# Interleaving the last two ternary feed-forward half-sequences at the end of the step schedule

A Trainium2 kernel in raw Bass, reviewed for correctness before it was run.

## The reference

~~~python
import numpy as np
import jax
import jax.numpy as jnp
def _softmax(x, axis=-1):
    return jax.nn.softmax(x, axis=axis)
def _gelu(x):
    return jax.nn.gelu(x, approximate=True)
def _silu(x):
    return jax.nn.silu(x)
def _sigmoid(x):
    return jax.nn.sigmoid(x)
def _layernorm(x, axis=-1, eps=1e-05):
    m = jnp.mean(x, axis=axis, keepdims=True)
    v = jnp.var(x, axis=axis, keepdims=True)
    return (x - m) / jnp.sqrt(v + eps)
def _scatter_add(tgt, idx, src, axis=0):
    return tgt.at[idx].add(src)
def _segment_sum(src, seg, n):
    return jax.ops.segment_sum(src, seg, n)
kernel_name = 'mk_seq_preln_d2_jaxref_r8_acc0ea'
def setup_inputs(seed: int=0):
    np.random.seed(seed)
    _w = jnp.asarray
    def _L0_attn_setup():
        import jax, jax.numpy as jnp
        import numpy as np
        key = jax.random.key(seed)
        ks = jax.random.split(key, 8)
        B, T, D = (4, 512, 128)
        d_inner, dt_rank, d_state = (256, 64, 16)
        s = 0.02
        f32 = jnp.float32
        return {'x': jax.random.normal(ks[0], (B, T, D), f32), 'in_proj_w': jax.random.normal(ks[1], (2 * d_inner, D), f32) * s, 'conv_w': jax.random.normal(ks[2], (d_inner, 1, 3), f32) * s, 'conv_b': jnp.zeros((d_inner,), f32), 'x_proj_w': jax.random.normal(ks[3], (dt_rank + 2 * d_state, d_inner), f32) * s, 'dt_proj_w': jax.random.normal(ks[4], (d_inner, dt_rank), f32) * s, 'dt_proj_b': jnp.zeros((d_inner,), f32), 'D_param': jnp.ones((d_inner,), f32), 'out_proj_w': jax.random.normal(ks[5], (D, d_inner), f32) * s}
    _L0_attn_in = _L0_attn_setup()
    def _L0_ffn_setup():
        import jax, jax.numpy as jnp
        import numpy as np
        BLOCK = 16
        _GRID = jnp.array([0.0, 0.5, 1.0, 1.5, 2.0, 3.0, 4.0, 6.0], dtype=jnp.float32)
        _MID = jnp.array([0.25, 0.75, 1.25, 1.75, 2.5, 3.5, 5.0], dtype=jnp.float32)
        def fp4_quant_dequant(x):
            shape = x.shape
            xb = x.reshape(shape[:-1] + (shape[-1] // BLOCK, BLOCK))
            scale = jnp.max(jnp.abs(xb), axis=-1, keepdims=True) / 6.0
            scale = jnp.maximum(scale, jnp.float32(1e-12))
            xn = xb / scale
            idx = jnp.searchsorted(_MID, jnp.abs(xn))
            q = _GRID[idx] * jnp.sign(xn) * scale
            return q.reshape(shape)
        def fp4_linear(x, w):
            xq = fp4_quant_dequant(x)
            wq = fp4_quant_dequant(w)
            return jnp.einsum('bsk,nk->bsn', xq, wq)
        key = jax.random.key(seed)
        k1, k2, k3, k4 = jax.random.split(key, 4)
        H, I = (128, 352)
        x = jax.random.normal(k1, (4, 512, H), dtype=jnp.float32)
        w_gate = jax.random.normal(k2, (I, H), dtype=jnp.float32) * 0.02
        w_up = jax.random.normal(k3, (I, H), dtype=jnp.float32) * 0.02
        w_down = jax.random.normal(k4, (H, I), dtype=jnp.float32) * 0.02
        return {'x': x, 'w_gate': w_gate, 'w_up': w_up, 'w_down': w_down}
    _L0_ffn_in = _L0_ffn_setup()
    def _L1_attn_setup():
        import jax, jax.numpy as jnp
        import numpy as np
        import math
        D_MODEL, D_C, D_R, NH = (128, 128, 32, 16)
        HD = D_MODEL // NH
        B, T = (2, 256)
        def _rope_tables(T, d_R):
            inv_freq = 1.0 / 10000.0 ** (jnp.arange(0, d_R, 2, dtype=jnp.float32) / d_R)
            t = jnp.arange(T, dtype=jnp.float32)
            freqs = jnp.outer(t, inv_freq)
            return (jnp.cos(freqs), jnp.sin(freqs))
        def _rotary_apply(x, cos, sin):
            d = x.shape[-1]
            x1, x2 = (x[..., :d // 2], x[..., d // 2:])
            return jnp.concatenate([x1 * cos - x2 * sin, x2 * cos + x1 * sin], axis=-1)
        key = jax.random.key(seed)
        ks = jax.random.split(key, 8)
        s = lambda fan_in: 1.0 / math.sqrt(fan_in)
        return {'x': jax.random.normal(ks[0], (B, T, D_MODEL), jnp.float32), 'W_kv_down': jax.random.normal(ks[1], (D_MODEL, D_C), jnp.float32) * s(D_MODEL), 'W_k_up': jax.random.normal(ks[2], (D_C, D_MODEL), jnp.float32) * s(D_C), 'W_v_up': jax.random.normal(ks[3], (D_C, D_MODEL), jnp.float32) * s(D_C), 'W_q': jax.random.normal(ks[4], (D_MODEL, D_MODEL), jnp.float32) * s(D_MODEL), 'W_q_rope': jax.random.normal(ks[5], (D_MODEL, D_R), jnp.float32) * s(D_MODEL), 'W_k_rope': jax.random.normal(ks[6], (D_C, D_R), jnp.float32) * s(D_C), 'W_o': jax.random.normal(ks[7], (D_MODEL, D_MODEL), jnp.float32) * s(D_MODEL)}
    _L1_attn_in = _L1_attn_setup()
    def _L1_ffn_setup():
        import jax, jax.numpy as jnp
        import numpy as np
        EPS = 1e-08
        def _ternary_linear(x, w):
            alpha = jnp.mean(jnp.abs(w))
            w_t = jnp.sign(w) * (jnp.abs(w) > 0.5 * alpha).astype(w.dtype)
            w_q = w + jax.lax.stop_gradient(w_t - w)
            d = x.shape[-1]
            rms = jnp.sqrt(jnp.sum(x * x, axis=-1, keepdims=True)) / jnp.sqrt(jnp.asarray(d, x.dtype))
            x_norm = x / (rms + EPS)
            return jnp.einsum('bsd,fd->bsf', x_norm, w_q)
        key = jax.random.key(seed)
        k1, k2, k3 = jax.random.split(key, 3)
        d_model, d_ff = (128, 512)
        B, S = (4, 512)
        x = jax.random.normal(k1, (B, S, d_model), dtype=jnp.float32)
        w_up = jax.random.normal(k2, (d_ff, d_model), dtype=jnp.float32) * 0.02
        w_down = jax.random.normal(k3, (d_model, d_ff), dtype=jnp.float32) * 0.02
        return {'x': x, 'w_up': w_up, 'w_down': w_down}
    _L1_ffn_in = _L1_ffn_setup()
    _d = {'L0_attn_x': _L0_attn_in['x'], 'L0_attn_in_proj_w': _L0_attn_in['in_proj_w'], 'L0_attn_conv_w': _L0_attn_in['conv_w'], 'L0_attn_conv_b': _L0_attn_in['conv_b'], 'L0_attn_x_proj_w': _L0_attn_in['x_proj_w'], 'L0_attn_dt_proj_w': _L0_attn_in['dt_proj_w'], 'L0_attn_dt_proj_b': _L0_attn_in['dt_proj_b'], 'L0_attn_D_param': _L0_attn_in['D_param'], 'L0_attn_out_proj_w': _L0_attn_in['out_proj_w'], 'L0_ffn_w_gate': _L0_ffn_in['w_gate'], 'L0_ffn_w_up': _L0_ffn_in['w_up'], 'L0_ffn_w_down': _L0_ffn_in['w_down'], 'L1_attn_W_kv_down': _L1_attn_in['W_kv_down'], 'L1_attn_W_k_up': _L1_attn_in['W_k_up'], 'L1_attn_W_v_up': _L1_attn_in['W_v_up'], 'L1_attn_W_q': _L1_attn_in['W_q'], 'L1_attn_W_q_rope': _L1_attn_in['W_q_rope'], 'L1_attn_W_k_rope': _L1_attn_in['W_k_rope'], 'L1_attn_W_o': _L1_attn_in['W_o'], 'L1_ffn_w_up': _L1_ffn_in['w_up'], 'L1_ffn_w_down': _L1_ffn_in['w_down']}
    _x0 = _d['L0_attn_x']
    _d['L0_attn_x'] = jax.random.normal(jax.random.fold_in(jax.random.key(seed), 1), (2, 1024, 128), dtype=_x0.dtype)
    del _x0
    return _d
def reference(L0_attn_x, L0_attn_in_proj_w, L0_attn_conv_w, L0_attn_conv_b, L0_attn_x_proj_w, L0_attn_dt_proj_w, L0_attn_dt_proj_b, L0_attn_D_param, L0_attn_out_proj_w, L0_ffn_w_gate, L0_ffn_w_up, L0_ffn_w_down, L1_attn_W_kv_down, L1_attn_W_k_up, L1_attn_W_v_up, L1_attn_W_q, L1_attn_W_q_rope, L1_attn_W_k_rope, L1_attn_W_o, L1_ffn_w_up, L1_ffn_w_down):
    def _L0_attn_ref(x, in_proj_w, conv_w, conv_b, x_proj_w, dt_proj_w, dt_proj_b, D_param, out_proj_w):
        import jax, jax.numpy as jnp
        import numpy as np
        d_inner = conv_b.shape[0]
        dt_rank = dt_proj_w.shape[1]
        xz = jnp.einsum('btd,ed->bte', x, in_proj_w)
        xs, z = jnp.split(xz, 2, axis=-1)
        xc = jnp.transpose(xs, (0, 2, 1))
        xc = jax.lax.conv_general_dilated(xc, conv_w, window_strides=(1,), padding=[(1, 1)], dimension_numbers=('NCH', 'OIH', 'NCH'), feature_group_count=d_inner)
        xc = xc + conv_b[None, :, None]
        xs = jnp.transpose(xc, (0, 2, 1))
        x_dbl = jnp.einsum('btc,ec->bte', xs, x_proj_w)
        dt = jnp.einsum('btr,cr->btc', x_dbl[..., :dt_rank], dt_proj_w) + dt_proj_b
        gate = jax.nn.sigmoid(jnp.mean(dt, axis=-1))
        def step(h, inp):
            g, xt = inp
            h_new = g[:, None] * h + (1.0 - g[:, None]) * xt
            return (h_new, h_new)
        h0 = jnp.zeros_like(xs[:, 0])
        _, ys = jax.lax.scan(step, h0, (gate.T, jnp.transpose(xs, (1, 0, 2))))
        y = jnp.transpose(ys, (1, 0, 2))
        y = y * jax.nn.silu(z) + D_param * xs
        return jnp.einsum('btc,dc->btd', y, out_proj_w)
    def _L0_ffn_ref(x, w_gate, w_up, w_down):
        import jax, jax.numpy as jnp
        import numpy as np
        BLOCK = 16
        _GRID = jnp.array([0.0, 0.5, 1.0, 1.5, 2.0, 3.0, 4.0, 6.0], dtype=jnp.float32)
        _MID = jnp.array([0.25, 0.75, 1.25, 1.75, 2.5, 3.5, 5.0], dtype=jnp.float32)
        def fp4_quant_dequant(x):
            shape = x.shape
            xb = x.reshape(shape[:-1] + (shape[-1] // BLOCK, BLOCK))
            scale = jnp.max(jnp.abs(xb), axis=-1, keepdims=True) / 6.0
            scale = jnp.maximum(scale, jnp.float32(1e-12))
            xn = xb / scale
            idx = jnp.searchsorted(_MID, jnp.abs(xn))
            q = _GRID[idx] * jnp.sign(xn) * scale
            return q.reshape(shape)
        def fp4_linear(x, w):
            xq = fp4_quant_dequant(x)
            wq = fp4_quant_dequant(w)
            return jnp.einsum('bsk,nk->bsn', xq, wq)
        gate = fp4_linear(x, w_gate)
        y = fp4_linear(x, w_up)
        h = jax.nn.silu(gate) * y
        return fp4_linear(h, w_down)
    def _L1_attn_ref(x, W_kv_down, W_k_up, W_v_up, W_q, W_q_rope, W_k_rope, W_o):
        import jax, jax.numpy as jnp
        import numpy as np
        import math
        D_MODEL, D_C, D_R, NH = (128, 128, 32, 16)
        HD = D_MODEL // NH
        B, T = (2, 256)
        def _rope_tables(T, d_R):
            inv_freq = 1.0 / 10000.0 ** (jnp.arange(0, d_R, 2, dtype=jnp.float32) / d_R)
            t = jnp.arange(T, dtype=jnp.float32)
            freqs = jnp.outer(t, inv_freq)
            return (jnp.cos(freqs), jnp.sin(freqs))
        def _rotary_apply(x, cos, sin):
            d = x.shape[-1]
            x1, x2 = (x[..., :d // 2], x[..., d // 2:])
            return jnp.concatenate([x1 * cos - x2 * sin, x2 * cos + x1 * sin], axis=-1)
        Bb, Tt, _ = x.shape
        cos, sin = _rope_tables(Tt, D_R)
        cos = cos[None]
        sin = sin[None]
        c_kv = x @ W_kv_down
        k_rope = _rotary_apply(c_kv @ W_k_rope, cos, sin)
        k = (c_kv @ W_k_up).reshape(Bb, Tt, NH, HD)
        v = (c_kv @ W_v_up).reshape(Bb, Tt, NH, HD)
        q = (x @ W_q).reshape(Bb, Tt, NH, HD)
        q_rope = _rotary_apply(x @ W_q_rope, cos, sin)
        scale = math.sqrt(HD + D_R)
        scores = jnp.einsum('bqhd,bkhd->bhqk', q, k)
        scores = scores + jnp.einsum('bqr,bkr->bqk', q_rope, k_rope)[:, None]
        scores = scores / scale
        causal = jnp.triu(jnp.ones((Tt, Tt), dtype=bool), k=1)
        scores = jnp.where(causal[None, None], -jnp.inf, scores)
        w = jax.nn.softmax(scores, axis=-1)
        attn = jnp.einsum('bhqk,bkhd->bqhd', w, v).reshape(Bb, Tt, D_MODEL)
        return attn @ W_o
    def _L1_ffn_ref(x, w_up, w_down):
        import jax, jax.numpy as jnp
        import numpy as np
        EPS = 1e-08
        def _ternary_linear(x, w):
            alpha = jnp.mean(jnp.abs(w))
            w_t = jnp.sign(w) * (jnp.abs(w) > 0.5 * alpha).astype(w.dtype)
            w_q = w + jax.lax.stop_gradient(w_t - w)
            d = x.shape[-1]
            rms = jnp.sqrt(jnp.sum(x * x, axis=-1, keepdims=True)) / jnp.sqrt(jnp.asarray(d, x.dtype))
            x_norm = x / (rms + EPS)
            return jnp.einsum('bsd,fd->bsf', x_norm, w_q)
        h = jax.nn.gelu(_ternary_linear(x, w_up), approximate=False)
        return _ternary_linear(h, w_down)
    x = L0_attn_x
    x = x + _L0_attn_ref(_layernorm(x, axis=-1), L0_attn_in_proj_w, L0_attn_conv_w, L0_attn_conv_b, L0_attn_x_proj_w, L0_attn_dt_proj_w, L0_attn_dt_proj_b, L0_attn_D_param, L0_attn_out_proj_w)
    x = x + _L0_ffn_ref(_layernorm(x, axis=-1), L0_ffn_w_gate, L0_ffn_w_up, L0_ffn_w_down)
    x = x + _L1_attn_ref(_layernorm(x, axis=-1), L1_attn_W_kv_down, L1_attn_W_k_up, L1_attn_W_v_up, L1_attn_W_q, L1_attn_W_q_rope, L1_attn_W_k_rope, L1_attn_W_o)
    x = x + _L1_ffn_ref(_layernorm(x, axis=-1), L1_ffn_w_up, L1_ffn_w_down)
    return x
_drawn_inputs = setup_inputs
def setup_inputs(seed=0):
    import zlib
    import numpy as np
    out = dict(_drawn_inputs(seed))
    spreads = {'L0_attn_conv_b': (0.0, 0.1),
     'L0_attn_dt_proj_b': (0.0, 0.8),
     'L0_attn_D_param': (1.0, 0.6)}
    factors = {'L0_attn_in_proj_w': 8.0,
     'L0_attn_conv_w': 8.0,
     'L0_attn_x_proj_w': 8.0,
     'L0_attn_dt_proj_w': 8.0,
     'L0_ffn_w_gate': 5.682,
     'L0_ffn_w_up': 5.466,
     'L0_ffn_w_down': 5.494}
    for name, (base, spread) in spreads.items():
        noise = np.random.default_rng([zlib.crc32(name.encode()), seed]).standard_normal(out[name].shape)
        drawn = base * np.exp(spread * noise) if base else spread * noise
        out[name] = jnp.asarray(drawn.astype(out[name].dtype))
    for name, factor in factors.items():
        out[name] = (out[name] * factor).astype(out[name].dtype)
    return out
~~~

## The kernel before

This version passed the check below.

Parts that the change does not touch are left out, as marked.

~~~python
import math
from contextlib import ExitStack
import concourse.bass as bass
from concourse import mybir
from concourse.alu_op_type import AluOpType as ALU
ACT = mybir.ActivationFunctionType
F32 = mybir.dt.float32
F16 = mybir.dt.float16
BF16 = mybir.dt.bfloat16
I32 = mybir.dt.int32
AX = mybir.AxisListType.X
P = 128
BANK = 512
BLOCK = 16
LN_EPS = 1e-5
RMS_EPS = 1e-8
MASKED = -1e30
ROUND = 1.5 * 2.0 ** 22
EXPONENT = 0x7F800000
ROPE, HD, NH, GH = 32, 8, 16, 4
SCORE_BANKS, MAX_BANKS, VALUE_BANK, SIDE_BANKS = (0, 1, 2), (3, 4), 5, (6, 7)
SUM_BANK = 7
def attention_pieces(tiles):
    half = tiles // 2
    out = []
    for lo in (0, half):
        for kt in range(lo + half):
            first = max(kt, lo)
            out.append((kt, first * P, (lo + half - first) * P, lo // half))
    return out
def score_units(pieces):
    return [(p, list(range(h, h + BANK // w)))
            for p, (_, _, w, _) in enumerate(pieces) for h in range(0, GH, BANK // w)]
def maximum_units(tiles):
    out = []
    half = tiles // 2
    for part in (0, 1):
        for qt in range(half * part, tiles):
            first = half * P * part
            keys = min((qt + 1) * P - first, half * P)
            per = BANK // keys
            out += [(qt, list(range(h, h + per)), first, keys, part) for h in range(0, GH, per)]
    return out
def front_steps(b, tiles, cts):
    C = (0, 1)
    out = [("stats", "A", b, c) for c in C]
    for c in C:
        out += [("norm", "A", b, c), ("turn", "A", b, c)]
    if b == 0:
        out += [("mixer_weights",)]
    for ct in range(cts):
        out += [("xs", b, ct, c) for c in C]
    out += [("conv", b, ct) for ct in range(cts)]
    out += [("z", b, ct, c) for ct in range(cts) for c in C]
    out += [("logit", b, c) for c in C]
    if b == 0:
        out += [("fp4_quant", n) for n in range(3)]
    out += [("drive", b, ct) for ct in range(cts)]
    out += [("scan", b, ct) for ct in range(cts)]
    out += [("glu", b, ct) for ct in range(cts)]
    if b == 0:
        out += [("fp4_turn", n) for n in range(3)]
    out += [("skip", b, ct) for ct in range(cts)]
    out += [("mix", b, c) for c in C]
    out += [("stats", "B", b, c) for c in C]
    for c in C:
        out += [("norm", "B", b, c), ("qx", b, c, 0), ("qx", b, c, 1), ("turn", "B", b, c)]
    for j in range(tiles // 2 + 1):
        if j < tiles // 2:
            out += [("gu", b, 2 * j), ("gu", b, 2 * j + 1), ("qh", b, j, 0)]
        if j:
            out += [("hq", b, 2 * j - 2), ("hq", b, 2 * j - 1)]
        if j < tiles // 2:
            out += [("qh", b, j, 1)]
        if j:
            out += [("down", b, 2 * j - 2), ("down", b, 2 * j - 1)]
        if j < tiles // 2:
            out += [("qh", b, j, 2)]
    if b == 0:
        out += [("rope_weights",)]
    out += [("stats", "C", b, c) for c in C]
    for c in C:
        out += [("norm", "C", b, c), ("turn", "C", b, c)]
    for c in C:
        out += [("ckv", b, c), ("q", b, c), ("k", b, c), ("rope", b, c), ("rope_split", b, c), ("v", b, c)]
    return out
def ternary_weights():
    return [("ternary_alpha",)] + [("ternary_quant", k, part) for k in (0, 1) for part in (0, 1)]
def one_gelu(b, c):
    return (b, c) != (1, 1)
def ternary_steps(b, c, tiles):
    half = range(c * tiles // 2, (c + 1) * tiles // 2)
    out = [("stats", "D", b, c), ("norm", "D", b, c), ("rms", b, c), ("rescale", b, c), ("turn", "D", b, c)]
    if one_gelu(b, c):
        out += [("up", b, n) for n in half] + [("gelu", b, c)]
        for n in half:
            out += [("hidden", b, n)]
            if n > half[0]:
                out += [("down2", b, n - 1)]
        out += [("down2", b, half[-1])]
    else:
        for n in range(half[0], half[-1] + 3):
            if n in half:
                out += [("up", b, n)]
            if n - 1 in half:
                out += [("hidden", b, n - 1)]
            if n - 2 in half:
                out += [("down2", b, n - 2)]
    return out + [("finish", b, c)]
LENGTHS = dict(stats=12, norm=9, turn=8, xs=12, conv=23, z=12, logit=13, drive=12, scan=12, glu=12, skip=12, mix=10, attn_turn=8, attn_out=10, qx=16, gu=10,
               qh=16, hq=6, down=5, ckv=9, q=9, k=9, v=6, rope=14, rope_split=12, rms=8, rescale=8, ternary_alpha=14,
               ternary_quant=12, fp4_turn=6, rope_weights=2, up=8, gelu=20, hidden=8, down2=9, finish=10)
MAX_SPAN = (-0.08, 0.86)
MIXER_SPAN, FRONT_SPAN, TERNARY_SPAN, LAST_SPAN = (0, 0.8), (-1.35, -1.2), (0.4, -0.6), (-0.5, 0.0)
EARLY = 11
def spread(steps, first, end):
    total = sum(LENGTHS[s[0]] for s in steps)
    put, done = [], 0
    for s in steps:
        put.append((first + (end - first) * done / total, s))
        done += LENGTHS[s[0]]
    return put
def schedule(B, tiles, cts, groups, pieces, units, n_max):
    n = len(pieces)
    ends = [max(p for p in range(n) if pieces[p][3] == h) for h in (0, 1)]
    last = B * groups
    front = front_steps(0, tiles, cts)
    behind_mixer = front.index(("stats", "B", 0, 0))
    before, beside = front[:behind_mixer], front[behind_mixer:]
    second = front_steps(1, tiles, cts)
    cut = second.index(("stats", "B", 1, 0))
    both = spread(beside, 0, 1) + spread(second[:cut], *MIXER_SPAN)
    start = before + [v[1] for v in sorted(both, key=lambda v: v[0])]
    put = spread(second[cut:], FRONT_SPAN[0], groups + FRONT_SPAN[1])
    put += spread(ternary_weights() + ternary_steps(0, 0, tiles) + ternary_steps(0, 1, tiles), groups + TERNARY_SPAN[0], last + TERNARY_SPAN[1])
    size = 2 * len(units)
    for i in range(last):
        at = 0
        for p in range(n):
            mine = [u for u in range(len(units)) if units[u][0] == p]
            for u in mine:
                put.append((i + at / size, ("score", i, u)))
                at += 2
            after = [u for u in range(len(units)) if units[u][0] == p + 1]
            lag = i + (at + 2 * len(after) - 1) / size
            put.append((lag, ("weigh", i, p)))
            if p in ends:
                h = ends.index(p)
                put.append((lag, ("take", i, h)))
                if i * 2 + h < 2 * last - 1:
                    put.append((lag + 6 / size, ("ops", i, h)))
        for j in range(n_max):
            put.append((i - 1 + MAX_SPAN[0] + (MAX_SPAN[1] - MAX_SPAN[0]) * j / n_max, ("max", i, j)))
        put.append((i - 1 + MAX_SPAN[1] + 0.01, ("max_rows", i)))
    for b in range(B - 1):
        for part in (0, 1):
            put.append(((b + 1) * groups + 0.15 + 0.04 * part, ("attn_turn", b, part)))
            put.append(((b + 1) * groups + 0.18 + 0.04 * part, ("attn_out", b, part)))
    early = [("attn_turn", B - 1, 0), ("attn_out", B - 1, 0)] + ternary_steps(B - 1, 0, tiles)
    put += spread(early[:EARLY], last + LAST_SPAN[0], last + LAST_SPAN[1])
    tail = early[EARLY:]
    put.sort(key=lambda v: v[0])
    out = start + [v[1] for v in put]
    out.append(("ops", last - 1, 1))
    out += [("attn_turn", B - 1, 1), ("attn_out", B - 1, 1)] + tail + ternary_steps(B - 1, 1, tiles)
    return out
def filled_banks(step):
    if step[0] == "gu":
        return [step + (0,), step + (1,)]
    if step[0] == "mixer_weights":
        return [step + (n,) for n in range(4)]
    if step[0] == "ternary_quant":
        return [step] if step[2] else []
    single = ("turn", "xs", "z", "logit", "mix", "hq", "down", "ckv", "q", "k", "rope", "v", "up", "hidden", "fp4_turn",
              "ternary_alpha", "attn_turn", "attn_out")
    return [step] if step[0] in single else []
def place_banks(steps, B):
    last = max(n for n, s in enumerate(steps) if s[0] == "weigh")
    first = min(n for n, s in enumerate(steps) if s[0] == "max")
    ternary = [n for n, s in enumerate(steps) if s[0] == "ternary_alpha"][0]
    bank, k = {}, 0
    for n, s in enumerate(steps):
        for u in filled_banks(s):
            ring = tuple(range(8)) if n < first else SIDE_BANKS
            if n > ternary:
                ring = SIDE_BANKS[:1] if n < last else tuple(range(7))
            bank[u] = ring[k % len(ring)]
            k += 1
    return bank
def two_layer_program(nc, x_in, in_proj_w, conv_w, conv_b, x_proj_w, dt_proj_w, dt_proj_b, D_param,
                      out_proj_w, w_gate, w_up4, w_down4, W_kv_down, W_k_up, W_v_up, W_q, W_q_rope,
                      W_k_rope, W_o, w_up, w_down, rotary, out):
    B, T, D = x_in.shape
    TB = T // P
    TH = TB // 2
    E = in_proj_w.shape[0] // 2
    CT = E // P
    R = dt_proj_w.shape[1]
    NI = w_gate.shape[0]
    F = w_up.shape[0]
    FT = F // P
    SCALE = 1.0 / math.sqrt(HD + ROPE)
    G = NH // GH
    KR = 3 * ROPE + 3 * HD
    SLOTS = 3
    VS = HD + 1
    PIECES = attention_pieces(TB)
    SCORES = score_units(PIECES)
    MAXIMA = maximum_units(TB)
    NP, NS, NM = len(PIECES), len(SCORES), len(MAXIMA)
    STEPS = schedule(B, TB, CT, G, PIECES, SCORES, NM)
    BANKS = place_banks(STEPS, B)
    KPARTS = [(k, min(P, NI - k)) for k in range(0, NI, P)]
    scores_until = lambda p: sum(u[0] <= p for u in SCORES)
    half_end = [max(p for p in range(NP) if PIECES[p][3] == h) for h in (0, 1)]
    assert T == 2 * BANK and D == P and len(KPARTS) == 3
    def seq(stage, c):
        return 2 * "ABCD".index(stage) + c
    def scaled_seq(stage, c):
        return 2 * "BD".index(stage) + c + 1
    def slot_dmas(i):
        loads = [8 if g % G < SLOTS else 2 for g in range(i % SLOTS, i + 1, SLOTS)]
        return 16 * sum(loads)
    with ExitStack() as ctx:
        def sb(name, shape, dt=F32):
            return ctx.enter_context(nc.sbuf_tensor(name, shape, dt))
        def sem(name):
            return ctx.enter_context(nc.semaphore(name))
        bank = [ctx.enter_context(nc.psum_tensor(f"bank{i}", [P, BANK], F32)) for i in range(8)]
        x = sb("x", [P, B * TB, D])
        xn = [sb(f"xn{b}", [P, TB, D]) for b in range(B)]
        xT = [sb(f"xT{b}", [P, T]) for b in range(B)]
        ident = sb("ident", [P, P])
        identb = sb("identb", [P, P], BF16)
        mask_qk = sb("mask_qk", [P, P], BF16)
        mask_kq = sb("mask_kq", [P, P], BF16)
        zerob = sb("zerob", [P, P], BF16)
        zerof = sb("zerof", [P, P])
        meanmat = sb("meanmat", [P, P])
        onesmat = sb("onesmat", [P, P])
        half_neg = sb("half_neg", [P, TH])
        half_pos = sb("half_pos", [P, TH])
        probs = [sb(f"probs{i}", [P, GH, BANK]) for i in range(2)]
        raw = probs[0][:].rearrange("p h q -> p (h q)")
        in_raw = raw[:, 0:2 * E].rearrange("p (n d) -> p n d", d=D)
        out_raw = raw[:, 2 * E:3 * E]
        wgu_raw = raw[:, 3 * E:3 * E + 6 * D].rearrange("p (i n d) -> p i n d", i=2, d=D)
        wd_raw = raw[:, 3 * E + 6 * D:3 * E + 6 * D + NI]
        winT = sb("winT", [P, 2 * E])
        woutT = sb("woutT", [P, CT, D])
        cw = sb("cw", [P, CT, 3])
        cb = sb("cb", [P, CT])
        dpar = sb("dpar", [P, CT])
        dtb = sb("dtb", [P, CT])
        dtw = sb("dtw", [P, CT, R])
        xpw = sb("xpw", [R, E])
        meanw = sb("meanw", [R, 1])
        gbias = sb("gbias", [P, 1])
        vrep = sb("vrep", [P, CT, P])
        xs = sb("xs", [P, CT, T + 2])
        xc = sb("xc", [P, CT, T])
        sz = sb("sz", [P, CT, T])
        gate = sb("gate", [P, T])
        drive = sb("drive", [P, CT, T])
        wguT = sb("wguT", [P, 2, NI])
        wdT = sb("wdT", [P, 3, D])
        QN = 2 * NI
        qa = sb("qa", [P, QN])
        qm = sb("qm", [P, QN])
        qr = sb("qr", [P, QN])
        bmax = sb("bmax", [P, QN // BLOCK])
        bscale = sb("bscale", [P, QN // BLOCK])
        binv = sb("binv", [P, QN // BLOCK])
        sgate = [sb(f"sgate{i}", [P, NI]) for i in range(2)]
        hprod = [sb(f"hprod{i}", [P, 2, NI]) for i in range(2)]
        hqT = [sb(f"hqT{i}", [P, 3, P]) for i in range(2)]
        wq = sb("wq", [P, D])
        wkd = sb("wkd", [P, D])
        wku = sb("wku", [P, D])
        wvu = sb("wvu", [P, D])
        wo = sb("wo", [P, D])
        wrope = sb("wrope", [P, 2, 2, ROPE])
        cossin = sb("cossin", [P, T])
        ckvT = sb("ckvT", [P, T])
        split = sb("split", [P, 4, T], F16)
        rsum = sb("rsum", [2 * ROPE, BANK])
        rot = sb("rot", [2 * ROPE, BANK])
        rsplit = [sb(f"rsplit{b}", [2 * ROPE, 2, T], F16) for b in range(B)]
        Qs = [sb(f"Qs{i}", [P, GH, T], F16) for i in range(SLOTS)]
        Ks = [sb(f"Ks{i}", [P, GH, T], F16) for i in range(SLOTS)]
        vaug = [sb(f"vaug{b}", [P, TB * NH * VS + 32]) for b in range(B)]
        mx = [sb(f"mx{i}", [P, GH, TB]) for i in range(2)]
        my = [sb(f"my{i}", [P, GH, TH]) for i in range(2)]
        negm = [sb(f"negm{i}", [GH * TB, P], F16) for i in range(2)]
        oT = [sb(f"oT{i}", [P, BANK]) for i in range(2)]
        rden = sb("rden", [P, TH, GH])
        wt_raw = [drive[:, 0, k * F:(k + 1) * F] for k in range(2)]
        tern, tneg = (drive[:, 1, k * F:(k + 1) * F] for k in range(2))
        wupT = sb("wupT", [P, F])
        wdnT = sb("wdnT", [P, FT, D])
        up_out = xc[:].rearrange("p n t -> p (n t)")[:, 0:TH * F]
        hg_half = xs[:].rearrange("p n t -> p (n t)")[:, 0:TH * F]
        hg = [hg_half[:, i * F:(i + 1) * F] for i in range(TH)]
        hT = [gate[:, i * F:(i + 1) * F].rearrange("p (n k) -> p n k", k=P) for i in range(2)]
        junk = sz[:, 0, 0:F]
        asum = sb("asum", [P, 2])
        thr = sb("thr", [P, 4])
        ssq = sb("ssq", [P, TB])
        rms = sb("rms", [P, TB])
        rinv = sb("rinv", [P, TB])
        ss2 = sb("ss2", [P, TB])
        rms2 = sb("rms2", [P, TB])
        rinv2 = sb("rinv2", [P, TB])
        bst = [[sb(f"bst{b}_{i}", [P, TH, 6]) for i in range(2)] for b in range(B)]
        mv = [[sb(f"mv{b}_{i}", [P, TH, 2]) for i in range(2)] for b in range(B)]
        veps = [[sb(f"veps{b}_{i}", [P, TH]) for i in range(2)] for b in range(B)]
        rstd = [[sb(f"rstd{b}_{i}", [P, TH]) for i in range(2)] for b in range(B)]
        scratch = nc.dram_tensor("split_scratch", (B, 2, NH, 3, HD, T), F16, kind="Internal").ap()
        x_dram = x_in.rearrange("b (n p) d -> p (b n) d", p=P)
        out_dram = out.rearrange("b (n p) d -> p (b n) d", p=P)
        n_load = {"x0": 1, "x1": 1, "x2": 1, "mixer": 8, "fp4": 5, "att": 8, "tern": 2}
        s_load = {n: sem("load_" + n) for n in n_load}
        s_ident, s_ones, s_pad = map(sem, ("ident", "ones", "pad"))
        s_stats, s_rstd, s_norm, s_xn, s_xnT, s_xT = (
            [sem(f"{name}{b}") for b in range(B)] for name in ("stats", "rstd", "norm", "xn", "xnT", "xT"))
        (s_wprep, s_wcopied, s_vrep, s_xs, s_raw, s_xc, s_z, s_tz, s_sz, s_logit, s_tgate, s_gates, s_drive, s_scan, s_glu, s_y, s_mix,
         s_x1) = map(sem, ("wprep", "wcopied", "vrep", "xs", "raw", "xc", "z", "tz", "sz", "logit", "tgate", "gates", "drive", "scan",
                           "glu", "y", "mix", "x1"))
        (s_w4, s_w4T, s_w4c, s_gu, s_sg, s_hp, s_hq, s_hqT, s_hqc, s_dn, s_x2) = map(
            sem, ("w4", "w4T", "w4c", "gu", "sg", "hp", "hq", "hqT", "hqc", "dn", "x2"))
        (s_wrope, s_qps, s_qhi, s_qlo, s_kps, s_khi, s_klo, s_ckv, s_ckvT, s_rps, s_rturn, s_rope, s_vps, s_v, s_stored) = map(
            sem, ("wrope", "qps", "qhi", "qlo", "kps", "khi", "klo", "ckv", "ckvT", "rps", "rturn", "rope", "vps", "v", "stored"))
        s_slot = [sem(f"slot{i}") for i in range(SLOTS)]
        (s_mps, s_mx, s_m, s_mT, s_negm, s_mrow, s_sps, s_exp, s_pv, s_oT, s_ops, s_attn, s_aTps, s_aT, s_wops, s_x3) = map(
            sem, ("mps", "mx", "m", "mT", "negm", "mrow", "sps", "exp", "pv", "oT", "ops", "attn", "aTps", "aT", "wops", "x3"))
        (s_asum, s_alpha, s_thr, s_tern, s_tT, s_tc, s_ssq, s_rms, s_up, s_upc, s_gelu, s_ss2, s_hTps, s_hT, s_dn2, s_rms2, s_x4,
         s_out) = map(sem, ("asum", "alpha", "thr", "tern", "ternT", "ternc", "ssq", "rms", "up", "upc", "gelu", "ss2", "hTps", "hT",
                            "dn2", "rms2", "x4", "out"))
        s_own = {e: sem("own_" + e) for e in ("dve", "act", "pool")}
        def linker(eng, name):
            n = [0]
            def link(ins):
                n[0] += 1
                ins.then_inc(s_own[name], 1)
                eng.wait_ge(s_own[name], n[0])
            return link
        def loaded(eng, name):
            eng.wait_ge(s_load[name], 16 * n_load[name])
        def run(parts):
            for name, *args in STEPS:
                if name in parts:
                    parts[name](*args)
        block = ctx.enter_context(nc.Block())
        @block.sync
        def _(sp):
            sp.dma_start(x[:, 0:TH, :], x_dram[:, 0:TH, :]).then_inc(s_load["x0"], 16)
            sp.dma_start(x[:, TH:TB, :], x_dram[:, TH:TB, :]).then_inc(s_load["x1"], 16)
            by_tile = lambda v: v.rearrange("(n p) -> p n", p=P)
            for dst, src in ((in_raw, in_proj_w.rearrange("(n p) d -> p n d", p=P)), (cw[:], conv_w.rearrange("(n p) a k -> p n (a k)", p=P)),
                             (cb[:], by_tile(conv_b)), (dpar[:], by_tile(D_param)), (dtb[:], by_tile(dt_proj_b)),
                             (dtw[:], dt_proj_w.rearrange("(n p) r -> p n r", p=P)), (xpw[:], x_proj_w[0:R, :]), (out_raw, out_proj_w)):
                sp.dma_start(dst, src, allow_slow_non_contiguous=True).then_inc(s_load["mixer"], 16)
            sp.wait_ge(s_pad, 1)
            for i, w in enumerate((w_gate, w_up4)):
                sp.dma_start(wgu_raw[:, i, 0:2, :], w[0:2 * P, :].rearrange("(n p) d -> p n d", p=P)).then_inc(s_load["fp4"], 16)
                sp.dma_start(wgu_raw[0:NI - 2 * P, i, 2, :], w[2 * P:NI, :]).then_inc(s_load["fp4"], 16)
# ... lines 367 to 459 left out
        def _(act):
# ... lines 461 to 563 left out
            def take(i, h):
# ... lines 565 to 567 left out
                nc.scalar.copy(oT[h][:], bank[VALUE_BANK][:]).then_inc(s_oT, 1)
            def attn_turn(b, c):
                act.wait_ge(s_aTps, 2 * b + c + 1)
                nc.scalar.copy(xT[b][:, half(c)], bank[BANKS["attn_turn", b, c]][:]).then_inc(s_aT, 1)
            def ternary_alpha():
                act.wait_ge(s_alpha, 1)
# ... lines 574 to 617 left out
            run(dict(turn=turn, mixer_weights=mixer_weights, xs=xs_of, z=z_of, logit=logit, fp4_turn=fp4_turn, gu=gu, hq=hq,
                     ckv=ckv, q=high("q", s_qps, 0, s_qhi), k=high("k", s_kps, 2, s_khi), v=values, max_rows=max_rows,
                     score=score, take=take, attn_turn=attn_turn, ternary_alpha=ternary_alpha, ternary_quant=ternary_quant,
                     rms=rms_of, up=up, gelu=gelu, hidden=hidden))
        @block.vector
        def _(dve):
            link = linker(dve, "dve")
            xtiles = lambda b, c: x[:, b * TB + c * TH:b * TB + (c + 1) * TH, :]
            def stats(stage, b, c):
                n = seq(stage, c)
# ... lines 628 to 678 left out
            def residual(name, filled, done):
# ... lines 680 to 683 left out
                return part
            blocks = lambda v: v.rearrange("p (n k) -> p n k", k=BLOCK)
            spread_out = lambda v, n: v[:, 0:n // BLOCK, None].broadcast_to((P, n // BLOCK, BLOCK))
            def q_scale(src, n):
                link(nc.vector.tensor_reduce(bmax[:, 0:n // BLOCK], blocks(src), AX, ALU.max, apply_absolute_value=True))
# ... lines 689 to 738 left out
            def qh(b, j, part):
                J = b * TH + j
# ... lines 741 to 838 left out
            run(dict(stats=stats, norm=norm, mixer_weights=mixer_weights, conv=conv, z=z_of, logit=logit, drive=drive_of, scan=scan, glu=glu, skip=skip,
                     mix=residual("mix", s_mix, s_x1), fp4_quant=fp4_quant, qx=qx, gu=gu, qh=qh, down=down, rope_weights=rope_weights,
                     q=low("q", 0, s_qhi, s_qlo), k=low("k", 2, s_khi, s_klo), rope=rope, rope_split=rope_split, max=maximum,
                     max_rows=max_rows, ops=ops, attn_out=residual("attn_out", s_wops, s_x3), ternary_alpha=ternary_alpha,
                     ternary_quant=ternary_quant, rescale=rescale, hidden=hidden, finish=finish))
        @block.tensor
        def _(pe):
# ... lines 846 to 1013 left out
            def ops(i, h):
                pe.wait_ge(s_oT, 2 * i + h + 1)
                dst = claim(MAX_BANKS[h], s_attn, 2 * i + h + 1)
                turns(dst, [oT[h][:, t * P:(t + 1) * P] for t in range(TH)]).then_inc(s_ops, 1)
            def attn_turn(b, c):
                pe.wait_ge(s_attn, 2 * G * (b + 1) - 1 + c)
                dst = claim(BANKS["attn_turn", b, c], s_aT, 2 * b + c + 1)
                turns(dst, [xn[b][:, c * TH + t, :] for t in range(TH)]).then_inc(s_aTps, 1)
            def attn_out(b, c):
                pe.wait_ge(s_aT, 2 * b + c + 1)
                dst = claim(BANKS["attn_out", b, c], s_x3, 2 * b + c + 1)
                for t in range(TH):
                    q = (c * TH + t) * P
# ... lines 1027 to 1059 left out
            run(dict(turn=turn, mixer_weights=mixer_weights, xs=in_proj("xs", 0, s_xs, s_raw), z=in_proj("z", E, s_z, s_sz),
                     logit=logit, mix=mix, fp4_turn=fp4_turn, gu=gu, hq=hq, down=down, ckv=project("ckv", wkd, s_ckv, s_ckvT),
                     q=project("q", wq, s_qps, s_qlo), k=project("k", wku, s_kps, s_klo), rope=rope, v=values, max=maximum,
                     max_rows=max_rows, score=score, weigh=weigh, ops=ops, attn_turn=attn_turn, attn_out=attn_out,
                     ternary_alpha=ternary_alpha, ternary_quant=ternary_quant, up=up, hidden=hidden, down2=down2))
_INS = ['L0_attn_x', 'L0_attn_in_proj_w', 'L0_attn_conv_w', 'L0_attn_conv_b', 'L0_attn_x_proj_w', 'L0_attn_dt_proj_w',
# ... lines 1066 to 1073 left out
def kernel(**inputs):
# ... lines 1075 to 1079 left out
    for name in _INS:
        a = np.ascontiguousarray(inputs[name])
        arrays[name + "_dram"] = a
        args.append(nc.dram_tensor(name + "_dram", a.shape, mybir.dt.from_np(a.dtype), kind="ExternalInput").ap())
# ... lines 1084 to 1086 left out
    args.append(nc.dram_tensor("rotary_dram", table.shape, F32, kind="ExternalInput").ap())
    args.append(nc.dram_tensor("out_dram", shape, F32, kind="ExternalOutput").ap())
# ... lines 1089 to 1092 left out
~~~

## The change

The end of the program used to finish the second batch's first half of the ternary feed-forward block, then run its second half from start to end. The change merges the two step lists with `spread`. The normalisation, projections and GELUs of the second half then fill the gaps that the transposes and down-projections of the first half leave on each engine. The compute engines still take their order from the one `STEPS` list, and banks are still assigned from it.

~~~diff
--- before.py
+++ after.py
@@ -161,10 +161,11 @@
     tail = early[EARLY:]
     put.sort(key=lambda v: v[0])
     out = start + [v[1] for v in put]
     out.append(("ops", last - 1, 1))
-    out += [("attn_turn", B - 1, 1), ("attn_out", B - 1, 1)] + tail + ternary_steps(B - 1, 1, tiles)
-    return out
+    out += [("attn_turn", B - 1, 1), ("attn_out", B - 1, 1)]
+    both = spread(tail, 0.1, 0.6) + spread(ternary_steps(B - 1, 1, tiles), 0, 1)
+    return out + [v[1] for v in sorted(both, key=lambda v: v[0])]
 def filled_banks(step):
     if step[0] == "gu":
         return [step + (0,), step + (1,)]
     if step[0] == "mixer_weights":
~~~

## The check

The check is the build for the chip, then a run in the instruction-level simulator with its race detector on. The run must end, and the outputs must be finite and agree with the reference within bounds. The ways it can end:

A. it passes
B. a data race: two accesses to the same memory (SBUF, PSUM or DRAM) that nothing orders, a PSUM bank conflict among them
C. a semaphore race: a wait that different increments can meet, or an increment or clear that is not ordered with a wait and can change what the wait sees
D. deadlock or hang: instructions wait on each other for ever, whether the build finds the cycle, the simulator stops, or the run times out
E. NaN or inf turns up in an output or on the way
F. wrong values: finite, but they differ from the reference by more than the check allows
G. a read of memory that was never written or still holds another tile's data, or an access out of bounds
H. the build refuses the kernel: no space, an operand or instruction that the hardware rules do not allow, or a check of the builder such as low-precision accumulation
I. the chip stops the program with an error

## The review, before the run

Sizes are B=2 and TB=8, so TH=4. `tail = early[EARLY:]` starts at `gelu(1,0)` and holds `hidden` 0..3, `down2` 0..3 and `finish(1,0)`. The bodies of `up`, `gelu`, `hidden`, `down2` and `finish` are not shown. Their counts are inferred from the visible style, such as `pe.wait_ge(s_aT, 2 * b + c + 1)`, which is a formula over indices rather than a position in `STEPS`.

**Merged order.** The tail has total length 98 and is placed on 0.1..0.6. The second list has total length 155 and is placed on 0..1.
- Tail: gelu .100, hidden0 .202, hidden1 .243, down2-0 .284, hidden2 .330, down2-1 .370, hidden3 .416, down2-2 .457, down2-3 .503, finish .54898.
- Second list: stats 0, norm .077, rms .135, rescale .187, turn .239, up4 .290, up5 .342, hidden4 .394, up6 .445, hidden5 .497, down2-4 .54839, up7 .606.

`hidden` therefore runs 0, 1, 2, **4, 3**, 5, 6, 7 on PE and DVE alike. `up`, `down2` and `finish` keep their order.

**hT, the least trusted place.** `hT` has two buffers carved from `gate`, surely used as n % 2. With N = 8b + n, the likely waits are:
- the copy of tile n waits for `s_hTps` at N+1 and `s_dn2` at N-1;
- `down2` waits for `s_hT` at N+1.

After hidden2, `s_hT` is 11. The copier reaches hidden4 next.
- It wants `s_hTps` at 13, which PE supplies because hidden3's transposes follow hidden4's without needing this copy.
- It wants `s_dn2` at 11, which PE also supplies, since down2-2 needs only `s_hT` at 11.
- The copy of tile 4 then raises `s_hT` to 12.

That 12 is what down2-3 waits for, but tile 3 has not been copied. PE may read `hT[1]` while hidden3's copy writes it, and nothing orders the two. The detector should report this. Without a detector, down2-3 could use tile 1's data.

**ss2.** The same swap likely affects `s_ss2`, if each tile's increment sits in its `hidden` step. On that reading: Its twelfth increment belongs to tile 4, so a consumer waiting for the whole half may read column 3 of `ss2` beside its write.

**hg reuse.** up4..up7 take the direct GELU path (`one_gelu(1,1)` is false), so they write `hg[0..3]`, which hidden 0..3 read.
- With a per-tile release (N+1-TH), up4 to up6 are satisfied in time.
- With a whole-half release, up4 waits for 12 while hidden4 stands ahead of hidden3 and needs up4's GELU. That is a cycle and a hang. This is the main rival outcome.

**SUM_BANK.** down2-4 precedes `finish(1,0)` in the list. These are PE and DVE steps, and `finish` needs only down2-3 and the norms. If down2 claims the bank against `s_x4`, PE waits and no cycle closes.

**PSUM ring.** `n > last` gives banks 0..6. The fills in order are attn_turn, attn_out, hidden0, turn, hidden1, up4, hidden2, up5, hidden4, hidden3, up6, hidden5, up7, hidden6, hidden7. Bank reuse is seven fills back: hidden4 follows attn_out, hidden3 follows hidden0, up6 follows turn. `claim` follows PE's order. hidden3's bank, whose release count is now early, is not taken again. Safe.

**xT and xn.** `turn D (1,1)` writes the second half of `xT[1]`. attn_out(1,1) precedes it, and up 0..3 read the first half. Safe.

**Stage counters.** `stats`, `norm`, `rms` and `rescale` of (1,1) still follow those of (1,0). Safe.

**Shapes, dtypes, capacity.** Nothing changes, so the build has no new reason to refuse. The arithmetic is unchanged where the order holds.

Passing would need the hidden counters to be taken from list position, and the visible code does not count that way.

Chances: A 6%, B 52%, C 3%, D 29%, E 1%, F 6%, G 1%, H 1%, I 1%.
Forecast: B

## The result

The version failed with a data race.

~~~text
RaceCondition: Single-core race (core 0)
WRITE(ss2) without proper synchronization with prior op READ(ss2) which is Pool instruction #70, but this WRITE is only synchronized with Pool instructions through #69.
Prior Instruction I-326 :  PL TensorTensor wait:S[ss2]>=12 out=[dt.float32@rms2_set:[[8, 128], [1, 4]]] in=[dt.float32@ss2_set:[[8, 128], [1, 4]], dt.float32@half_pos_set:[[4, 128], [1, 4]]] op=AluOpType.pow  update:S[own_pool]++1
Current Instruction I-1736 : ACT Activation wait:S[gelu]>=12 out=[dt.float32@sz_set:[[2048, 128], [1, 512]], dt.float32@ss2_set+3:[[8, 128], [1, 1]]] in=[dt.float32@xs_set+1536:[[2052, 128], [1, 512]], 0, 1, 0] func=ActivationFunctionType.Square  update:S[own_act]++1
~~~

## The repair

A later version passed the same check. Against the failing version:

~~~diff
--- before.py
+++ after.py
@@ -157,20 +157,22 @@
             put.append(((b + 1) * groups + 0.15 + 0.04 * part, ("attn_turn", b, part)))
             put.append(((b + 1) * groups + 0.18 + 0.04 * part, ("attn_out", b, part)))
     early = [("attn_turn", B - 1, 0), ("attn_out", B - 1, 0)] + ternary_steps(B - 1, 0, tiles)
     put += spread(early[:EARLY], last + LAST_SPAN[0], last + LAST_SPAN[1])
     tail = early[EARLY:]
     put.sort(key=lambda v: v[0])
     out = start + [v[1] for v in put]
     out.append(("ops", last - 1, 1))
     out += [("attn_turn", B - 1, 1), ("attn_out", B - 1, 1)]
-    both = spread(tail, 0.1, 0.6) + spread(ternary_steps(B - 1, 1, tiles), 0, 1)
-    return out + [v[1] for v in sorted(both, key=lambda v: v[0])]
+    final = ternary_steps(B - 1, 1, tiles)
+    norm_end = final.index(("turn", "D", B - 1, 1))
+    both = spread(final[:norm_end], 0, 0.8) + spread(tail, 0.1, 1)
+    return out + [v[1] for v in sorted(both, key=lambda v: v[0])] + final[norm_end:]
 def filled_banks(step):
     if step[0] == "gu":
         return [step + (0,), step + (1,)]
     if step[0] == "mixer_weights":
         return [step + (n,) for n in range(4)]
     if step[0] == "ternary_quant":
         return [step] if step[2] else []
     single = ("turn", "xs", "z", "logit", "mix", "hq", "down", "ckv", "q", "k", "rope", "v", "up", "hidden", "fp4_turn",
               "ternary_alpha", "attn_turn", "attn_out")
~~~

## Why

**The fault.** The lines `both = spread(tail, 0.1, 0.6) + spread(ternary_steps(B - 1, 1, tiles), 0, 1)` and the sort that follows put hidden tiles out of index order. Semaphore waits that count tiles by index then stop meaning what they did.

**The order.**
- `tail` begins at `gelu(1,0)` and has total length 98. `hidden(1,3)` has 62 of those units before it, so it sits at 0.1 + 0.5·62/98 = 0.416.
- The second list has total length 155. `hidden(1,4)` has 61 units before it, so it sits at 61/155 = 0.394.
- The sorted order of `hidden` is therefore 0, 1, 2, 4, 3, 5, 6, 7. The compute engines walk the same `STEPS` through `run`; ScalarE issues tile 4's Square in `up(1,4)`, at 45/155 = 0.290, so it too takes tile 4 before tile 3.

**Matching the message to the trip.**
- The write goes to `ss2_set+3` and reads `xs_set+1536`. Since 1536 = 3·512, that is `hg[3]`, and column 3 of `ss2` is tile n = 3.
- Its wait `S[gelu]>=12` fits 8·1 + 3 + 1, which is batch 1.
- The Pool instruction reads columns 0 to 3 of `ss2` after `S[ss2]>=12`. That fits 8 for batch 0 plus 4 for the first half of batch 1.

**How the race arises.**
- With one increment of `s_ss2` per tile, batch 0 gives 8 and tiles 0, 1, 4 of batch 1 bring it to 11.
- Tile 2's `hidden` step, whose Square writes another column, makes it 12. The Square printed in the message raises `own_act`, so the `s_ss2` increment itself sits in code not shown. Pool is released and reads column 3.
- ScalarE then issues tile 3's Square, which writes column 3. Its printed wait is on `gelu` alone and it has no edge from Pool #70, hence "only synchronized with Pool instructions through #69".
- The tool calls the read the prior operation, so Pool had read column 3 before this sum was written. `ss2` has `TB` columns and no batch index, so by the code that column still held batch 0's tile 3. The value would be finite but stale.

In the version before, `tail` was followed by the whole second list, so list order equalled index order and the twelfth increment was tile 3's.

**The repair.**
- `norm_end = final.index(("turn", "D", B - 1, 1))` cuts the second list. Only `final[:norm_end]` (stats, norm, rms, rescale) is merged with `tail`, and `+ final[norm_end:]` is placed after all of it.
- No `hidden`, `up` or `down2` of the second half can now precede `hidden(1,3)`, so the twelfth increment is tile 3's again. This is a cure, because the count again stands for the data. It gives up interleaving the second half's projections with the first half's in the step list.
- The span numbers (0 to 0.8 and 0.1 to 1) have nothing to do with the fault. `spread` keeps each list's own order, and the merged part of `final` contains no `hidden` step, so other spans would leave the hidden order the same. They only place the work.

**Not settled.** The bodies of `hidden`, `up` and the Pool code are left out of the print, so the one increment per tile and its place cannot be checked on the lines shown. The tool names only this race. Whether the swap also breaks `hT` (`down2(1,3)` released by tile 4's copy) or the reuse of `hg` is not shown. The repaired order removes the interleaving of the two halves' tiles that they rest on.

## On a chip

Yes, it could well do harm: Pool can take the square root of batch 0's sum for tile 3 and scale 128 rows of batch 1 by the wrong norm. This rests on the tool message, which finds nothing ordering the two accesses, and on the Trainium skill's page "Trainium Architecture — The Big Picture", which says that engines run in parallel and synchronise only through semaphores. The size of the error was not measured.

## The review in hindsight

The forecast was right, and so was the cause in outline: the count of 12 on `s_ss2` no longer stands for tile 3. A useful step was to compute the merged positions instead of trusting the spans: hidden4 at .394 against hidden3 at .416, giving the order "0, 1, 2, **4, 3**, 5, 6, 7", though the Square of tile 4 that counts in `s_ss2` sits in `up(1,4)`, at .290. It then asked what index-based counts mean under that order.

The race that the tool printed is the one under **ss2**: "Its twelfth increment belongs to tile 4, so a consumer waiting for the whole half may read column 3 of `ss2` beside its write." In the kernel tile 4's increment is the eleventh and tile 2's the twelfth. The message confirms column 3 and the count of 12.

One real flaw is the ranking. `hT` was called the least trusted place and got the longest argument, while `ss2` got two sentences. The `hT` case needed guessed waits on `s_hTps`, `s_dn2` and `s_hT`. The `ss2` case needed three guesses: one increment per tile, its place in the `hidden` step, which was wrong for tile 4, and a wait for the whole half. The `ss2` paragraph also stopped short of the consequence: `ss2 = sb("ss2", [P, TB])` has no batch index, so the value read early is batch 0's.

The 29% for a hang rested on a whole-half release of `hg`. The run reported a race instead, and that release rule remains unseen.

## What to carry to other kernels

When a change reorders steps in a shared schedule, compute the merged order in numbers and check each family of steps that increments one semaphore. A wait for "count ≥ k" names particular data only while the first k increments come from the steps the formula assumes. Buffers reused from an earlier batch can make the slip quiet, since the early reader finds old finite values. When interleaving two passes, check whether steps that share a counter stay in index order, and check buffer releases and bank reuse separately under the merged order.
